# A change to a kernel

A Trainium2 kernel in raw Bass. Each change is traced through the code before it is run; then its result is given, and at the end why.

## The inputs

From the reference program:

~~~python
kernel_name = 'mk_adj_resnorm_d2_adj_r2_da5f37'
~~~

The reference program's inputs, by name, type and shape:

~~~text
x: float32 [6144, 128]
adj: float32 [6144, 6144]
L0_gnn_u: float32 [6144, 2]
L0_gnn_W1: float32 [128, 128]
L0_gnn_b1: float32 [128]
L0_gnn_W2: float32 [128, 128]
L0_gnn_b2: float32 [128]
L0_gnn_Wg: float32 [256, 128]
L0_gnn_bg: float32 [128]
L0_gnn_Wn: float32 [128, 2]
L0_gnn_bn: float32 [2]
L0_gnn_g_in: float32 [128]
L0_gnn_b_in: float32 [128]
L0_gnn_g_out: float32 [128]
L0_gnn_b_out: float32 [128]
L1_gnn_weight: float32 [128, 128]
L1_gnn_bias: float32 [128]
~~~

## The kernel

This version passes the check below. Parts that the changes do not touch are left out, as marked.

~~~python
from contextlib import ExitStack
import concourse.bass as bass
from concourse import mybir
F32 = mybir.dt.float32
F32R = mybir.dt.float32r
BF16 = mybir.dt.bfloat16
ALU = mybir.AluOpType
ACT = mybir.ActivationFunctionType
P = 128
BLK = 4
CW = BLK * P
GW = BLK * CW
HW = GW // 2
RING = 5
SPLITS = 4
AREA = 2 * CW
WHOLE_FIRST = {0: range(12)}
WHOLE_SECOND = ()
ADD_ON_PE = 4
SUBTRACT_ON_DVE = 4
ON_DVE_FROM = 11
LN_EPS = 1e-5
U_EPS = 1e-10
MIN_NORM = 1e-15
MIN_NORM2 = 1e-30
MAX_NORM = 0.996
ATANH_CLIP = 0.9999998807907104
ATANH_MAX_NORM = 3.1063027
SERIES_BELOW2 = 0.0025
def known(c):
    return max(0, c - 1 if c >= CLOSE else c - 2)
def first_layer_row(c, nch):
    both, single = list(range(known(c))), list(range(known(c), nch))
    out = []
    for k in range(nch):
        if (2 * (k + 1) * known(c) + nch) // (2 * nch) > (2 * k * known(c) + nch) // (2 * nch):
            out.append((c, both.pop(0), True, True))
        else:
            out.append((c, single.pop(0), True, False))
    return out
def second_layer(nch):
    a, b = nch - 2, nch - 1
    opening = ([(0, q) for q in range(a)] + [(1, q) for q in range(a)] + [(0, a), (1, a)]
               + [(2, q) for q in range(4)] + [(0, b)] + [(2, q) for q in range(4, 8)] + [(1, b)]
               + [(2, q) for q in range(8, nch)])
    rows, left = [0, 1, 2], list(range(3, nch))
    while left:
        rows.append(left.pop(0))
        if left:
            rows.append(left.pop())
    tiles = opening + [(c, q) for c in rows[3:] for q in range(known(c), nch)]
    return [(c, q, False, True) for c, q in tiles], rows
LATE = 6
STORE_AFTER = 15
RELOAD_AFTER = 4
CLOSE = 12
DVE_FIRST = {"m2m": (5, 0), "part": (4, 2), "gate": (3, 0), "q": (7, 0), "fuse": (9, 5), "stats1": (9, 7),
             "nm1": (10, 9), "resid": (10, 9), "curv0": (14, 3), "affine": (11, 10), "stats2": (13, 10),
             "curv1": (18, 13), "nm2": (14, 12), "curv2": (18, 13), "tc": (20, 15), "k": (20, 19), "beta": (22, 21),
             "xtl": (24, 22)}
ACT_FIRST = {"mx": (2, 0), "tq": (9, 2), "tanh": (9, 5), "y1": (13, 10), "x1": (19, 14), "x1t": (19, 21),
             "ln": (20, 16), "scale": (21, 21), "xth": (24, 23)}
PE_FIRST = {"l0": (2, 0), "tr": (14, 12), "mx": (21, 19)}
DVE_SECOND = {"take": 3, "floor": 7, "norms": 11, "add": 15, "mean": 18}
ACT_SECOND = {"relu": 7, "tanh": 14, "norm": 21}
PE_SECOND = {"turn": 2}
def split_homes(halves, nch):
    n2 = 2 * nch * nch
    pairs = {("ring", i): (0, n2 * 9) for i in range(SPLITS)}
    pairs.update({("early", i): (0, 2 * nch * (6 if i < 2 else 10)) for i in range(4)})
    pairs.update({("late", i): (n2, n2 * 9) for i in range(6)})
    free = {k: a for k, (a, b) in pairs.items()}
    home, wait, last = {}, {}, {}
    for m in halves:
        k = min((k for k in pairs if m < pairs[k][1]), key=lambda k: (free[k], k))
        home[m], wait[m] = k, free[k]
        free[k], last[k] = m + 1, m
    return home, wait, last
def build(nc, x, adjT, u, w1, b1, w2, b2, wg, bg, wn, bn, g_in, b_in, g_out, b_out, w_hyp, b_hyp, out):
    N = x.shape[0] * x.shape[1] // P
    NCH = N // CW
    NB = N // P
    assert NCH == 12
    again, ROWS = second_layer(NCH)
    TILES = [t for c in range(NCH) for t in first_layer_row(c, NCH)] + again
    NT = len(TILES)
    N2 = NCH * NCH
    ORDER = {c: o for o, c in enumerate(ROWS)}
    ENDS = [2 * (1 + max(n for n in range(N2, NT) if TILES[n][0] == c)) for c in ROWS]
    FIRST = {(c, l2): min(n for n, t in enumerate(TILES) if t[0] == c and t[3 if l2 else 2] and (n < N2 or known(c) == 0 or not l2))
             for c in range(NCH) for l2 in (False, True) if not l2 or known(c)}
    PART_ROWS = [c for c in range(NCH) if known(c)]
    LASTBOTH = {c: max(n for n in range(N2) if TILES[n][0] == c and TILES[n][3]) for c in PART_ROWS}
    START2 = {c: min(n for n in range(N2, NT) if TILES[n][0] == c) for c in range(NCH)}
    STOP2 = {c: max(n for n in range(N2, NT) if TILES[n][0] == c) for c in range(NCH)}
    WHOLE = {n for n, (c, q, l1, l2) in enumerate(TILES) if n < N2 and q in WHOLE_FIRST.get(c, ())
             or n >= N2 and q in WHOLE_SECOND}
    HALVES = [m for m in range(2 * NT) if m // 2 not in WHOLE]
    SPLIT_COUNT = {m: i + 1 for i, m in enumerate(HALVES)}
    HOME, FREE, LAST_USE = split_homes(HALVES, NCH)
    with ExitStack() as ctx:
        def sb(name, shape, dt=F32):
            return ctx.enter_context(nc.sbuf_tensor(name, shape, dt))
        A = sb("A", [P, RING, GW])
        AH = sb("AH", [P, SPLITS, HW], F32R)
        AL = sb("AL", [P, SPLITS, HW], F32R)
        FULL = sb("FULL", [P, 3, CW])
        XGH = sb("XGH", [P, N], F32R)
        XGL = sb("XGL", [P, N], F32R)
        XTH = sb("XTH", [P, N], F32R)
        XTL = sb("XTL", [P, N], F32R)
        PART = sb("PART", [P, len(PART_ROWS), CW])
        XR = sb("XR", [P, CW])
        XNT = sb("XNT", [P, CW])
        GB = sb("GB", [P, CW])
        TH = sb("TH", [P, CW])
        FU = sb("FU", [P, CW])
        X1 = sb("X1", [P, CW])
        X1T = sb("X1T", [P, CW])
        HY = sb("HY", [P, CW])
        JUNK = sb("JUNK", [P, 2 * CW], BF16)
        IW = sb("IW", [P, P + 2])
        ident = IW[:, 0:P]
        RX = sb("RX", [P, 2 * P])
        RS = sb("RS", [P, 3 * P])
        RM = sb("RM", [P, P + 1])
        GINC = sb("GINC", [P, 1])
        BINC = sb("BINC", [P, 1])
        GOUT = sb("GOUT", [P, P])
        BOUT = sb("BOUT", [P, P])
        HB = sb("HB", [P, P])
        HBC = sb("HBC", [P, 1])
        BNB = sb("BNB", [P, 2])
        BP = sb("BP", [P, CW], BF16)
        BR = sb("BR", [P, CW], BF16)
        ones = sb("ones", [P, P], BF16)
        NHALF = sb("NHALF", [P, 2 * BLK])
        NEG = sb("NEG", [P, BLK])
        B4 = PART[:, 0, :]
        WH = PART[:, 1, 0:P]
        U = sb("U", [P, NB * 2])
        LG = sb("LG", [P, 2, BLK, 2])
        TOP = sb("TOP", [P, 2, BLK])
        SM = sb("SM", [P, 2, BLK])
        GATE = sb("GATE", [P, NB])
        GATET = sb("GATET", [NB, P])
        BS = sb("BS", [P, BLK, 6])
        MVP = sb("MVP", [P, 3, BLK, 2])
        VP = sb("VP", [P, 3, BLK])
        RSP = sb("RSP", [P, 3, BLK])
        NMP = sb("NMP", [P, 3, BLK])
        MV1 = sb("MV1", [P, BLK, 2])
        MV2 = sb("MV2", [P, BLK, 2])
        MV3 = sb("MV3", [P, 2, BLK, 2])
        small = {n: sb("r_" + n, [P, BLK]) for n in (
            "v1", "rs1", "nm1", "v2", "rs2", "nm2", "sq",
            "m2", "pxy", "m2m", "minv", "t", "q", "th", "tq", "rsc", "x2", "w", "uu", "a", "b", "den", "num", "ax", "bw",
            "bb", "rk", "ra", "alpha", "beta")}
        pair = {n: sb("p_" + n, [P, 2 * BLK]) for n in ("n", "inv", "t", "tc", "ser", "la", "lb", "k")}
        SR = sb("SR", [P, 2, 2 * BLK])
        SINV = sb("SINV", [P, 2, 2 * BLK])
        third = {n: sb("e_" + n, [P, 2, BLK]) for n in ("w", "nr", "t", "th", "rc", "cf", "coef", "v", "rs", "nm")}
        y2 = sb("y2", [P, 1])
        hbs = sb("hbs", [P, 5])
        PS = ctx.enter_context(nc.psum_tensor("PS", [P, 8, CW], F32))
        E = PS[:, 4:8, :]
        xnt_dram = nc.dram_tensor("xnt_scratch", [NCH * P, CW], F32).ap()
        gate_dram = nc.dram_tensor("gate_scratch", [NCH, CW], F32).ap()
        x1_dram = nc.dram_tensor("x1_scratch", [NCH * P, CW], F32).ap()
        S = {}
        for name in (
                "ld0a", "ld0b", "ld1a", "ld1b", "ld2a", "ld2b", "ld3a", "ld3b", "ld4a", "ld4b",
                "hi", "lo", "used",
                "xin0", "xin1", "xin2", "urow", "norm_vecs", "weights", "vecs", "const", "ident_ready",
                "gum1", "gum2", "gumbel", "pre_v", "pre_rs", "pre_nm", "pre_y", "pre_tr", "pre_xt", "pre_x",
                "gate_arg", "gate_exp", "gates", "xgf", "xgh", "xgl", "gate_tr", "gate_rows", "gate_stored",
                "xnt_stored0", "xnt_stored1", "epi_in",
                "hb_sq", "hb_norm", "hb_tanh", "hb_ready", "y2_ready", "rm_psum", "rm_ready", "wt_scaled", "bias_ready",
                "s1_gated", "l0_mm", "tanh", "v1", "rs1", "nm1", "y1", "v2", "rs2", "nm2", "x1_ready", "x1_stored",
                "x1_tr", "x1t", "mx", "sq1", "m2m", "minv", "q", "tq", "n8", "inv8", "tc", "lns", "alphabeta", "scaled",
                "h", "xth", "xtl", "part_saved",
                "s2_taken", "s2_tr", "coef", "relu", "sq3", "s2max", "s2inv", "n3", "th3", "x1_back", "v3", "rs3", "nm3", "res",
                "res_stored", "dve_link", "pool_link"):
            S[name] = ctx.enter_context(nc.semaphore("s_" + name))
        block = ctx.enter_context(nc.Block())
        class Link:
            def __init__(self, eng, s, nop=False):
                self.eng, self.s, self.nop, self.n = eng, s, nop, 0
            def __call__(self, ins):
                self.n += 1
                ins.then_inc(self.s, 1)
                self.eng.wait_ge(self.s, self.n)
                if self.nop:
                    self.eng.nop(nofuse=True)
        def wait_n(eng, name, value):
            if value > 0:
                eng.wait_ge(S[name], value)
        def b4(ap):
            return ap.rearrange("p (o d) -> p o d", o=1).to_broadcast([P, BLK, P])
        def v4(ap):
            return ap.rearrange("p (b d) -> p b d", b=BLK)
        def blk(t):
            return slice(t * P, (t + 1) * P)
        def xcols(c):
            return slice(c * CW, (c + 1) * CW)
        XIN = (XR, FU, GB)
        YB = (TH, X1)
        XNTB = (XNT, X1T)
        TAKEN = (GB, XNT)
        RELU = (TH, HY)
        RESULT = (XR, X1T, FU, X1)
        def tbank(k):
            return PS[:, 4 + 3 * (k % 2), :]
        def xbanks(k):
            return PS[:, 5:7, :] if k % 2 == 0 else PS[:, 2:4, :]
        def xcell(k, t):
            return xbanks(k)[:, t // 2, (t % 2) * (P + 2):(t % 2) * (P + 2) + P + 2]
        def xlogits(k):
            return xbanks(k)[:, :, 0:2 * (P + 2)].rearrange("p b (i c) -> p b i c", c=P + 2)[:, :, :, P:P + 2]
        def gate_cols(k):
            return slice(k * BLK, (k + 1) * BLK)
        def area(m, ring, first_features, second_features):
            kind, i = HOME[m]
            if kind == "ring":
                return ring[:, i, :]
            at, features = (i + 2, second_features) if kind == "early" else (i, first_features)
            return features[:, at * AREA:(at + 1) * AREA]
        def high(m):
            return area(m, AH, XGH, XTH)
        def low(m):
            return area(m, AL, XGL, XTL)
        def whole(q):
            return FULL[:, q % 3, :]
        def rows_at(c):
            front = c - 1 if 1 <= c <= NCH else None
            back = c - 2 if 2 <= c <= NCH + 1 else None
            return front, back
        def first_places(table):
            out = {}
            for c in range(1, NCH + 2):
                for event, after in table.items():
                    out.setdefault(2 * NCH * c + after[c > LATE], []).append((event, c))
            return out
        def second_places(table):
            out = {}
            for o, end in enumerate(ENDS):
                for event, after in table.items():
                    out.setdefault(end + after, []).append((event, o))
            return out
        def last_place(*tables):
            return max(max(t) for t in tables) + 1
        @block.sync
        def _(sp):
            def load_x(k):
                if k >= 3:
                    sp.wait_ge(S["pre_y"], k - 2)
                sp.dma_start(XIN[k % 3][:, :], x[k * P:(k + 1) * P, :]).then_inc(S[f"xin{k % 3}"], 16)
            def store_xnt(k):
                sp.wait_ge(S["pre_xt"], k + 1)
                sp.dma_start(xnt_dram[k * P:(k + 1) * P, :], XNTB[k % 2][:, :]).then_inc(S[f"xnt_stored{k % 2}"], 16)
            def load_a(n):
                c, q = TILES[n][:2]
                row = (c * NCH + q) * P
                for h, name in enumerate("ab"):
                    if n >= RING:
                        if n - RING in WHOLE:
                            sp.wait_ge(S["used"], 2 * (n - RING) + h + 1)
                        else:
                            sp.wait_ge(S["lo"], SPLIT_COUNT[2 * (n - RING) + h])
                    sp.dma_start(A[:, n % RING, h * HW:(h + 1) * HW],
                                 adjT[row:row + P, h * HW:(h + 1) * HW]).then_inc(S[f"ld{n % RING}{name}"], 16)
            def load_front(f):
                wait_n(sp, "l0_mm", f)
                wait_n(sp, "v2", f)
                sp.dma_start(GB[:, :], gate_dram[f:f + 1, :].partition_broadcast(P)).then_inc(S["epi_in"], 16)
                sp.dma_start(XNT[:, :], xnt_dram[f * P:(f + 1) * P, :]).then_inc(S["epi_in"], 16)
                sp.dma_start(XR[:, :], x[f * P:(f + 1) * P, :]).then_inc(S["epi_in"], 16)
            def store_x1(f):
                sp.wait_ge(S["x1_ready"], f + 1)
                sp.dma_start(x1_dram[f * P:(f + 1) * P, :], X1[:, :]).then_inc(S["x1_stored"], 16)
            def reload(o):
                c = ROWS[o]
                if o == 0:
                    sp.wait_ge(S["x1_stored"], 16 * NCH)
                    sp.wait_ge(S["v2"], NCH)
                if o == 1:
                    sp.wait_ge(S["mx"], NCH)
                if o == 2:
                    sp.wait_ge(S["x1_ready"], NCH)
                if o == 3:
                    sp.wait_ge(S["x1_tr"], NCH)
                if o >= 4:
                    sp.wait_ge(S["res_stored"], 16 * (o - 3))
                sp.dma_start(RESULT[o % 4][:, :], x1_dram[c * P:(c + 1) * P, :]).then_inc(S["x1_back"], 16)
            def store(o):
                c = ROWS[o]
                sp.wait_ge(S["res"], o + 1)
                sp.dma_start(out[c * P:(c + 1) * P, :], RESULT[o % 4][:, :]).then_inc(S["res_stored"], 16)
            load_x(0)
            for t, v in ((GINC, g_in), (BINC, b_in)):
                sp.dma_start(t[:, :], v.rearrange("(p o) -> p o", o=1)).then_inc(S["norm_vecs"], 16)
            sp.dma_start(U[:, :], u).then_inc(S["urow"], 16)
            sp.dma_start(BNB[:, :], bn.partition_broadcast(P)).then_inc(S["urow"], 16)
            sp.dma_start(IW[:, P:P + 2], wn).then_inc(S["norm_vecs"], 16)
            load_x(1)
            load_x(2)
            load_a(0)
            for t, v in ((HB[:, :], b_hyp), (B4[:, 0:P], b1), (B4[:, P:2 * P], bg), (B4[:, 2 * P:3 * P], b2), (B4[:, 3 * P:], b1),
                         (GOUT[:, :], g_out), (BOUT[:, :], b_out)):
                sp.dma_start(t, v.partition_broadcast(P)).then_inc(S["vecs"], 16)
            sp.dma_start(HBC[:, :], b_hyp.rearrange("(p o) -> p o", o=1)).then_inc(S["vecs"], 16)
            for t, v in ((RX[:, 0:P], w1), (RX[:, P:2 * P], wg[0:P, :]), (RS[:, 0:P], w2),
                         (RS[:, P:2 * P], wg[P:2 * P, :]), (RS[:, 2 * P:3 * P], w2), (WH, w_hyp)):
                sp.dma_start(t, v).then_inc(S["weights"], 16)
            load_a(1)
            load_x(3)
            load_a(2)
            load_x(4)
            load_a(3)
            store_xnt(0)
            store_xnt(1)
            for n in range(4, NCH):
                store_xnt(n - 2)
                if n + 1 < NCH:
                    load_x(n + 1)
                load_a(n)
            for k in range(NCH - 2, NCH):
                store_xnt(k)
                load_a(k + 2)
            load_a(NCH + 2)
            for n in range(NCH + 3, NT):
                c, k = n // NCH, n % NCH
                if n == 16:
                    sp.wait_ge(S["gate_rows"], 1)
                    sp.dma_start(gate_dram.rearrange("c (t p) -> (c t) p", p=P), GATET[:, :]).then_inc(S["gate_stored"], 16)
                if n == 17:
                    sp.wait_ge(S["gate_stored"], 16)
                    sp.wait_ge(S["xnt_stored0"], 16 * (NCH // 2))
                    sp.wait_ge(S["xnt_stored1"], 16 * (NCH // 2))
                    load_front(0)
                if c >= 2 and c <= NCH + 1 and k == 0:
                    store_x1(c - 2)
                if 1 <= c < NCH and k == 10:
                    load_front(c)
                for o, end in enumerate(ENDS):
                    if n == end // 2 + STORE_AFTER:
                        store(o)
                    if n == end // 2 + RELOAD_AFTER:
                        reload(o)
                load_a(n)
            for o, end in enumerate(ENDS):
                if end // 2 + RELOAD_AFTER >= NT:
                    reload(o)
            for o, end in enumerate(ENDS):
                if end // 2 + STORE_AFTER >= NT:
                    store(o)
            sp.wait_ge(S["res_stored"], 16 * NCH)
        @block.gpsimd
        def _(pool):
            g = nc.gpsimd
            r = {k: v[:, :] for k, v in small.items()}
            link = Link(pool, S["pool_link"], nop=True)
            g.memset(ident, 0.0).then_inc(S["ident_ready"], 1)
            g.memset(ones[:, :], 1.0)
            g.memset(NHALF[:, :], -0.5)
            g.memset(NEG[:, :], -1.0)
            g.memset(BP[:, :], 0.0).then_inc(S["const"], 1)
            pool.wait_ge(S["ident_ready"], 1)
            g.affine_select(out=ident, in_=ident, compare_op=ALU.not_equal, fill=1.0, base=0,
                            pattern=[[-1, P]], channel_multiplier=1).then_inc(S["ident_ready"], 1)
            pool.wait_ge(S["const"], 1)
            def rstd_pre(k):
                pool.wait_ge(S["pre_v"], k + 1)
                pool.nop(nofuse=True)
                g.tensor_tensor(RSP[:, k % 3, :], VP[:, k % 3, :], NHALF[:, 0:BLK], ALU.pow).then_inc(S["pre_rs"], 1)
            for k in range(6):
                rstd_pre(k)
            pool.wait_ge(S["hb_sq"], 1)
            pool.nop(nofuse=True)
            link(g.tensor_scalar(hbs[:, 1:2], hbs[:, 0:1], MIN_NORM2, None, ALU.max))
            link(g.tensor_tensor(hbs[:, 2:3], hbs[:, 1:2], NHALF[:, 0:1], ALU.pow))
            g.tensor_tensor(hbs[:, 3:4], hbs[:, 1:2], hbs[:, 2:3], ALU.mult).then_inc(S["hb_norm"], 1)
            for k in range(6, 10):
                rstd_pre(k)
            pool.wait_ge(S["hb_tanh"], 1)
            pool.nop(nofuse=True)
            link(g.tensor_scalar(hbs[:, 4:5], hbs[:, 4:5], MAX_NORM, None, ALU.min))
            link(g.tensor_tensor(hbs[:, 4:5], hbs[:, 4:5], hbs[:, 2:3], ALU.mult))
            link(g.tensor_tensor(HB[:, :], HB[:, :], hbs[:, 4:5].to_broadcast([P, P]), ALU.mult))
            g.tensor_tensor(HBC[:, :], HBC[:, :], hbs[:, 4:5], ALU.mult).then_inc(S["hb_ready"], 1)
            for k in range(10, NCH):
                rstd_pre(k)
            def pow_half(after, count, dst, src, done):
                pool.wait_ge(S[after], count)
                pool.nop(nofuse=True)
                g.tensor_tensor(dst, src, NHALF[:, 0:src.shape[-1]], ALU.pow).then_inc(S[done], 1)
            def first(event, c):
                front, back = rows_at(c)
                if event == "m2m" and back is not None:
                    pow_half("m2m", back + 1, r["minv"], r["m2m"], "minv")
                if event == "stats1" and front is not None:
                    pow_half("v1", front + 1, r["rs1"], r["v1"], "rs1")
                if event == "stats2" and front is not None:
                    pow_half("v2", front + 1, r["rs2"], r["v2"], "rs2")
                if event == "curv2":
                    part = slice(0 if front is not None else BLK, 2 * BLK if back is not None else BLK)
                    pow_half("n8", c, pair["inv"][:, part], pair["n"][:, part], "inv8")
            def second(event, o):
                e = {k: t[:, o % 2, :] for k, t in third.items()}
                sr, sinv = SR[:, o % 2, :], SINV[:, o % 2, :]
                if event == "floor" and o >= ON_DVE_FROM:
                    pow_half("s2max", o + 1 - ON_DVE_FROM, sinv, sr, "s2inv")
                if event == "floor" and o < ON_DVE_FROM:
                    pool.wait_ge(S["sq3"], o + 1)
                    pool.nop(nofuse=True)
                    link(g.tensor_scalar(sr, sr, MIN_NORM2, None, ALU.max))
                    link(g.tensor_tensor(sinv, sr, NHALF[:, :], ALU.pow))
                    link(g.tensor_tensor(e["nr"], sinv[:, BLK:], sr[:, BLK:], ALU.mult))
                    link(g.tensor_scalar(e["w"], sinv[:, 0:BLK], ATANH_MAX_NORM, 1.0, ALU.mult, ALU.min))
                    link(g.tensor_tensor(e["nr"], e["nr"], e["w"], ALU.mult))
                    g.tensor_scalar(e["t"], e["nr"], MIN_NORM, None, ALU.max).then_inc(S["n3"], 1)
                    pool.wait_ge(S["n3"], o + 1)
                    pool.nop(nofuse=True)
                    link(g.tensor_tensor(e["rc"], e["t"], NEG[:, :], ALU.pow))
                    pool.wait_ge(S["th3"], o + 1)
                    pool.nop(nofuse=True)
                    link(g.tensor_scalar(e["cf"], e["th"], MAX_NORM, None, ALU.min))
                    link(g.tensor_tensor(e["cf"], e["cf"], e["rc"], ALU.mult))
                    g.tensor_tensor(e["coef"], e["cf"], e["w"], ALU.mult).then_inc(S["coef"], 1)
                if event == "add":
                    pow_half("v3", o + 1, e["rs"], e["v"], "rs3")
            events, results = first_places(DVE_FIRST), second_places(DVE_SECOND)
            for m in range(last_place(events, results)):
                for event, c in events.get(m, []):
                    first(event, c)
                for event, o in results.get(m, []):
                    second(event, o)
        @block.scalar
        def _(act):
            a = nc.scalar
            r = {k: v[:, :] for k, v in small.items()}
            act.wait_ge(S["gum1"], 1)
            a.activation(U[:, :], U[:, :], ACT.Ln).then_inc(S["gum2"], 1)
            act.wait_ge(S["gum1"], 2)
            a.activation(U[:, :], U[:, :], ACT.Ln).then_inc(S["gum2"], 1)
            def normalize(k):
                act.wait_ge(S["pre_nm"], k + 1)
                wait_n(act, "pre_tr", k - 1)
                for t in range(BLK):
                    last = a.activation(YB[k % 2][:, blk(t)], XIN[k % 3][:, blk(t)], ACT.Identity,
                                        bias=NMP[:, k % 3, t:t + 1], scale=RSP[:, k % 3, t:t + 1])
                last.then_inc(S["pre_y"], 1)
            def transposed(k):
                if k == 0:
                    act.wait_ge(S["norm_vecs"], 48)
                act.wait_ge(S["pre_tr"], k + 1)
                wait_n(act, "pre_x", k - 1)
                wait_n(act, f"xnt_stored{k % 2}", 16 * (k // 2))
                a.activation(XNTB[k % 2][:, :], tbank(k), ACT.Identity, bias=BINC[:, 0:1],
                             scale=GINC[:, 0:1]).then_inc(S["pre_xt"], 1)
            def gate_exp(k):
                act.wait_ge(S["gate_arg"], k + 1)
                a.activation(LG[:, k % 2, :, :], LG[:, k % 2, :, :], ACT.Exp).then_inc(S["gate_exp"], 1)
            def gated(k):
                act.wait_ge(S["gates"], k + 1)
                wait_n(act, "used", 2 * (k - 2))
                wait_n(act, "xgl", k - 2)
                for t in range(BLK):
                    last = a.activation(whole(k)[:, blk(t)], xcell(k, t)[:, 0:P], ACT.Copy,
                                        scale=GATE[:, k * BLK + t:k * BLK + t + 1])
                last.then_inc(S["xgf"], 1)
            def gated_high(k):
                act.wait_ge(S["xgf"], k + 1)
                a.activation(XGH[:, xcols(k)], whole(k), ACT.Copy).then_inc(S["xgh"], 1)
            def split_high(m):
                n, h = m // 2, m % 2
                if n in WHOLE:
                    return
                act.wait_ge(S[f"ld{n % RING}{'ab'[h]}"], 16 * (n // RING + 1))
                wait_n(act, "used", FREE[m])
                a.activation(high(m), A[:, n % RING, h * HW:(h + 1) * HW], ACT.Copy).then_inc(S["hi"], 1)
            def hyp_setup(k):
                if k == 1:
                    act.wait_ge(S["vecs"], 128)
                    a.activation(JUNK[:, 0:P], HB[:, :], ACT.Square, accum_out=hbs[:, 0:1]).then_inc(S["hb_sq"], 1)
                if k == 4:
                    act.wait_ge(S["hb_norm"], 1)
                    a.activation(hbs[:, 4:5], hbs[:, 3:4], ACT.Tanh).then_inc(S["hb_tanh"], 1)
                if k == 7:
                    act.wait_ge(S["hb_ready"], 1)
                    a.activation(JUNK[:, 0:P], HB[:, :], ACT.Square, accum_out=y2[:, 0:1]).then_inc(S["y2_ready"], 1)
            normalize(0)
            normalize(1)
            transposed(0)
            normalize(2)
            gate_exp(0)
            transposed(1)
            gated(0)
            gate_exp(1)
            for k in range(NCH):
                if k + 2 < NCH:
                    transposed(k + 2)
                if k + 1 < NCH:
                    gated(k + 1)
                if k + 3 < NCH:
                    normalize(k + 3)
                gated_high(k)
                if k + 2 < NCH:
                    gate_exp(k + 2)
                hyp_setup(k)
            act.wait_ge(S["gate_tr"], 1)
            a.activation(GATET[:, :], PS[0:NB, 7, 0:P], ACT.Copy).then_inc(S["gate_rows"], 1)
            def first(event, c):
                front, back = rows_at(c)
                if event == "mx" and back is not None:
                    act.wait_ge(S["mx"], back + 1)
                    wait_n(act, "xtl", back)
                    a.activation(v4(HY[:, :]), E[:, :, 0:P], ACT.Copy)
                    for t in range(BLK):
                        a.activation(JUNK[:, blk(t)], E[:, t, 0:P], ACT.Square, accum_out=small["m2"][:, t:t + 1])
                    a.activation(r["pxy"], E[:, :, P], ACT.Copy).then_inc(S["sq1"], 1)
                if event == "tq" and back is not None:
                    act.wait_ge(S["q"], back + 1)
                    a.activation(r["th"], r["q"], ACT.Tanh).then_inc(S["tq"], 1)
                if event == "tanh" and front is not None:
                    act.wait_ge(S["l0_mm"], front + 1)
                    a.activation(v4(TH[:, :]), E[:, :, P:2 * P], ACT.Tanh, scale=0.5).then_inc(S["tanh"], 1)
                if event == "y1" and front is not None:
                    act.wait_ge(S["nm1"], front + 1)
                    for t in range(BLK):
                        last = a.activation(FU[:, blk(t)], FU[:, blk(t)], ACT.Identity, bias=small["nm1"][:, t:t + 1],
                                            scale=small["rs1"][:, t:t + 1])
                    last.then_inc(S["y1"], 1)
                if event == "x1" and front is not None:
                    act.wait_ge(S["nm2"], front + 1)
                    wait_n(act, "x1_stored", 16 * front)
                    for t in range(BLK):
                        last = a.activation(X1[:, blk(t)], FU[:, blk(t)], ACT.Identity, bias=small["nm2"][:, t:t + 1],
                                            scale=small["rs2"][:, t:t + 1])
                    last.then_inc(S["x1_ready"], 1)
                if event == "x1t" and front is not None:
                    act.wait_ge(S["x1_tr"], front + 1)
                    a.activation(X1T[:, :], E[:, 0, :], ACT.Copy).then_inc(S["x1t"], 1)
                if event == "ln":
                    part = slice(0 if front is not None else BLK, 2 * BLK if back is not None else BLK)
                    act.wait_ge(S["tc"], c)
                    a.activation(pair["la"][:, part], pair["tc"][:, part], ACT.Ln, bias=1.0, scale=1.0)
                    a.activation(pair["lb"][:, part], pair["tc"][:, part], ACT.Ln, bias=1.0, scale=-1.0).then_inc(S["lns"], 1)
                if event == "scale" and back is not None:
                    act.wait_ge(S["alphabeta"], back + 1)
                    for t in range(BLK):
                        a.activation(HY[:, blk(t)], HY[:, blk(t)], ACT.Copy,
                                     scale=small["alpha"][:, t:t + 1]).then_inc(S["scaled"], 1)
                if event == "xth" and back is not None and back not in WHOLE_SECOND:
                    act.wait_ge(S["h"], back + 1)
                    act.wait_ge(S["used"], 2 * NCH * back)
                    a.activation(XTH[:, xcols(back)], HY[:, :], ACT.Copy).then_inc(S["xth"], 1)
            def result(event, o):
                i = o % 2
                if event == "relu":
                    act.wait_ge(S["s2_tr"], o + 1)
                    if o == 1:
                        act.wait_ge(S["h"], NCH)
                    wait_n(act, "v3", o - 1)
                    a.activation(RELU[i][:, :], E[:, i, :], ACT.Relu).then_inc(S["relu"], 1)
                    for t in range(BLK):
                        a.activation(JUNK[:, blk(t)], E[:, i, blk(t)], ACT.Square, accum_out=SR[:, i, t:t + 1])
                    act.wait_ge(S["relu"], o + 1)
                    for t in range(BLK):
                        last = a.activation(JUNK[:, blk(BLK + t)], RELU[i][:, blk(t)], ACT.Square, accum_out=SR[:, i, BLK + t:BLK + t + 1])
                    last.then_inc(S["sq3"], 1)
                if event == "tanh":
                    act.wait_ge(S["n3"], o + 1)
                    a.activation(third["th"][:, i, :], third["t"][:, i, :], ACT.Tanh).then_inc(S["th3"], 1)
                if event == "norm":
                    act.wait_ge(S["nm3"], o + 1)
                    for t in range(BLK):
                        last = a.activation(RESULT[o % 4][:, blk(t)], RESULT[o % 4][:, blk(t)], ACT.Identity,
                                            bias=third["nm"][:, i, t:t + 1], scale=third["rs"][:, i, t:t + 1])
                    last.then_inc(S["res"], 1)
            act.wait_ge(S["rm_psum"], 1)
            a.activation(RM[:, :], PS[:, 4, 0:P + 1], ACT.Copy).then_inc(S["rm_ready"], 1)
            events, results = first_places(ACT_FIRST), second_places(ACT_SECOND)
            for m in range(2 * NCH, max(2 * NT, last_place(events, results))):
                if m < 2 * NT:
                    split_high(m)
                for event, c in events.get(m, []):
                    first(event, c)
                for event, o in results.get(m, []):
                    result(event, o)
        @block.vector
        def _(dve):
            v = nc.vector
            r = {k: t[:, :] for k, t in small.items()}
            link = Link(dve, S["dve_link"])
            dve.wait_ge(S["urow"], 32)
            v.tensor_scalar(U[:, :], U[:, :], U_EPS, 1.0, ALU.max, ALU.min).then_inc(S["gum1"], 1)
            def stats(src, mv, var, done):
                for t in range(BLK):
                    last = v.bn_stats(BS[:, t, :], src[:, blk(t)])
                link(last)
                dve.nop(nofuse=True)
                for t in range(BLK):
                    last = v.bn_aggr(mv[:, t, :], BS[:, t, :])
                link(last)
                v.tensor_scalar(var, mv[:, :, 1], LN_EPS, None, ALU.add).then_inc(S[done], 1)
            def neg_mean(mv, rs, nm, done):
                v.scalar_tensor_tensor(out=nm, in0=mv[:, :, 0], scalar=-1.0, in1=rs, op0=ALU.mult,
                                       op1=ALU.mult).then_inc(S[done], 1)
            def stats_pre(k):
                dve.wait_ge(S[f"xin{k % 3}"], 16 * (k // 3 + 1))
                wait_n(dve, "pre_rs", k - 2)
                stats(XIN[k % 3], MVP[:, k % 3, :, :], VP[:, k % 3, :], "pre_v")
            def neg_mean_pre(k):
                dve.wait_ge(S["pre_rs"], k + 1)
                wait_n(dve, "pre_y", k - 2)
                neg_mean(MVP[:, k % 3, :, :], RSP[:, k % 3, :], NMP[:, k % 3, :], "pre_nm")
            def gate_begin(k):
                lg, top = LG[:, k % 2, :, :], TOP[:, k % 2, :]
                dve.wait_ge(S["pre_x"], k + 1)
                link(v.tensor_tensor(lg.rearrange("p (b i) c -> p b i c", b=2), xlogits(k),
                                     U[:, k * 2 * BLK:(k + 1) * 2 * BLK].rearrange("p (b i c) -> p b i c", b=2, c=2), ALU.add))
                link(v.tensor_tensor(top, lg[:, :, 0], lg[:, :, 1], ALU.max))
                v.tensor_tensor(lg, lg, top.rearrange("p (b o) -> p b o", o=1).to_broadcast([P, BLK, 2]),
                                ALU.subtract).then_inc(S["gate_arg"], 1)
            def gate_end(k):
                lg, top, sm, gate = LG[:, k % 2, :, :], TOP[:, k % 2, :], SM[:, k % 2, :], GATE[:, gate_cols(k)]
                dve.wait_ge(S["gate_exp"], k + 1)
                link(v.tensor_tensor(sm, lg[:, :, 0], lg[:, :, 1], ALU.add))
                link(v.reciprocal(sm, sm))
                link(v.tensor_tensor(lg, lg, sm.rearrange("p (b o) -> p b o", o=1).to_broadcast([P, BLK, 2]), ALU.mult))
                link(v.tensor_tensor(top, lg[:, :, 1], lg[:, :, 0], ALU.is_gt))
                link(v.tensor_tensor(top, top, lg[:, :, 1], ALU.add))
                v.tensor_tensor(gate, top, lg[:, :, 1], ALU.subtract).then_inc(S["gates"], 1)
            def gated_low(k):
                dve.wait_ge(S["xgh"], k + 1)
                v.tensor_tensor(XGL[:, xcols(k)], whole(k), XGH[:, xcols(k)].bitcast(F32),
                                ALU.subtract).then_inc(S["xgl"], 1)
            def split_low(m):
                n, h = m // 2, m % 2
                if n in WHOLE:
                    return
                dve.wait_ge(S["hi"], SPLIT_COUNT[m])
                v.tensor_tensor(low(m), A[:, n % RING, h * HW:(h + 1) * HW], high(m).bitcast(F32),
                                ALU.subtract).then_inc(S["lo"], 1)
            def prepare():
                dve.wait_ge(S["weights"], 16 * 6)
                v.tensor_scalar(RX[:, 0:P], RX[:, 0:P], 0.5, None, ALU.mult)
                v.tensor_scalar(RS[:, 0:P], RS[:, 0:P], -0.5, None, ALU.mult).then_inc(S["wt_scaled"], 1)
                dve.wait_ge(S["vecs"], 128)
                dve.wait_ge(S["const"], 1)
                link(v.tensor_tensor(B4[:, 0:P], B4[:, 0:P], B4[:, 2 * P:3 * P], ALU.subtract))
                v.tensor_scalar(B4[:, 0:P], B4[:, 0:P], 0.5, None, ALU.mult)
                link(v.tensor_scalar(B4[:, 3 * P:], B4[:, 3 * P:], 0.5, None, ALU.mult))
                for row in (0, 32):
                    v.tensor_copy(BP[row:row + 1, :], B4[row:row + 1, :])
                    link(v.tensor_copy(BR[:, :], B4[:, :]))
                    link(v.tensor_tensor(B4[:, :], B4[:, :], BR[:, :], ALU.subtract))
                v.tensor_copy(BP[64:65, :], B4[64:65, :]).then_inc(S["bias_ready"], 1)
            stats_pre(0)
            dve.wait_ge(S["gum2"], 1)
            v.tensor_scalar(U[:, :], U[:, :], -1.0, U_EPS, ALU.mult, ALU.add).then_inc(S["gum1"], 1)
            stats_pre(1)
            neg_mean_pre(0)
            dve.wait_ge(S["gum2"], 2)
            v.scalar_tensor_tensor(out=U[:, :].rearrange("p (b k) -> p b k", k=2),
                                   in0=U[:, :].rearrange("p (b k) -> p b k", k=2), scalar=-1.0,
                                   in1=BNB[:, :].rearrange("p (o k) -> p o k", o=1).to_broadcast([P, NB, 2]),
                                   op0=ALU.mult, op1=ALU.add).then_inc(S["gumbel"], 1)
            stats_pre(2)
            neg_mean_pre(1)
# ... lines 672 to 715 left out
            def first(event, c):
# ... lines 717 to 734 left out
                if event == "fuse" and front is not None:
                    dve.wait_ge(S["tanh"], front + 1)
                    link(v.scalar_tensor_tensor(out=v4(FU[:, :]), in0=v4(TH[:, :]), scalar=1.0, in1=E[:, :, 0:P],
                                                op0=ALU.add, op1=ALU.mult))
# ... lines 739 to 808 left out
            def result(event, o):
                i, c = o % 2, ROWS[o]
                e = {k: t[:, i, :] for k, t in third.items()}
                if event == "take":
                    dve.wait_ge(S["used"], ENDS[o])
                    wait_n(dve, "s2_tr", o - 1)
                    acc = PS[:, o % 4, :]
# ... lines 816 to 828 left out
                if event == "add":
# ... lines 830 to 838 left out
                    for t in range(BLK):
                        last = v.scalar_tensor_tensor(out=RESULT[o % 4][:, blk(t)], in0=RELU[i][:, blk(t)],
                                                      scalar=e["coef"][:, t:t + 1], in1=RESULT[o % 4][:, blk(t)],
                                                      op0=ALU.mult, op1=ALU.add)
                    link(last)
                    stats(RESULT[o % 4], MV3[:, i, :, :], e["v"], "v3")
                if event == "mean":
                    dve.wait_ge(S["rs3"], o + 1)
                    wait_n(dve, "res", o - 1)
                    neg_mean(MV3[:, i, :, :], e["rs"], e["nm"], "nm3")
            events, results = first_places(DVE_FIRST), second_places(DVE_SECOND)
            for m in range(2 * NCH, max(2 * NT, last_place(events, results))):
                if m < 2 * NT:
                    split_low(m)
                for event, c in events.get(m, []):
# ... lines 854 to 857 left out
        def _(pe):
# ... lines 859 to 861 left out
            def transposes(k):
                pe.wait_ge(S["pre_y"], k + 1)
                wait_n(pe, "pre_xt", k - 1)
                for t in range(BLK):
                    last = p.transpose(tbank(k)[:, blk(t)], YB[k % 2][:, blk(t)], ident)
                last.then_inc(S["pre_tr"], 1)
            def rows_and_logits(k):
                pe.wait_ge(S["pre_xt"], k + 1)
                wait_n(pe, "xgf", k - 1)
                for t in range(BLK):
                    last = p.matmul(xcell(k, t), XNTB[k % 2][:, blk(t)], IW[:, :], start=True, stop=True)
                last.then_inc(S["pre_x"], 1)
            def product(acc, hi, lo, q, t, m, start, stop):
                st = slice(q * CW + t * P, q * CW + (t + 1) * P)
                if m // 2 in WHOLE:
                    return p.matmul(acc, whole(q)[:, blk(t)], A[:, m // 2 % RING, t * CW:(t + 1) * CW], start=start, stop=stop)
                mv = slice((t % 2) * CW, (t % 2 + 1) * CW)
                p.matmul(acc, hi[:, st], high(m)[:, mv], start=start, stop=False)
                p.matmul(acc, hi[:, st], low(m)[:, mv], start=False, stop=False)
                return p.matmul(acc, lo[:, st], high(m)[:, mv], start=False, stop=stop)
# ... lines 882 to 976 left out
            def turn(o):
                i = o % 2
                pe.wait_ge(S["s2_taken"], o + 1)
                if o < 2:
                    pe.wait_ge(S["sq1"], NCH)
                else:
                    pe.wait_ge(S["sq3"], o - 1)
                for t in range(BLK):
                    last = p.transpose(E[:, i, blk(t)], TAKEN[i][:, blk(t)], ident)
                last.then_inc(S["s2_tr"], 1)
            events, results = first_places(PE_FIRST), second_places(PE_SECOND)
            for m in range(2 * NCH, max(2 * NT, last_place(events, results))):
                if m < 2 * NT:
                    half(m)
                for event, c in events.get(m, []):
# ... lines 992 to 994 left out
_INS = ["x", "adjT", "u", "w1", "b1", "w2", "b2", "wg", "bg", "wn", "bn", "g_in", "b_in", "g_out", "b_out",
        "w_hyp", "b_hyp"]
def kernel(**inputs):
# ... lines 998 to 1014 left out
    for name in _INS:
        a = np.ascontiguousarray(host[name])
        arrays[f"in_{name}_dram"] = a
        args.append(nc.dram_tensor(f"in_{name}_dram", a.shape, mybir.dt.from_np(a.dtype), kind="ExternalInput").ap())
    args.append(nc.dram_tensor("out_0_dram", (nch * P, CW), F32, kind="ExternalOutput").ap())
# ... lines 1020 to 1024 left out
~~~

## The check

Each version is built for the chip and then run in the instruction-level simulator with its race detector on. The run must end, and the outputs must be finite and agree with the reference within bounds. A version can fail by a data race, a semaphore race, a deadlock, NaN or inf, wrong values, a read of memory that it has not written, or a refusal by the build. The simulator fills memory that was never written with NaN and refuses most reads of bytes that still belong to an earlier tile. The race detector takes semaphore waits and drains, with what follows from them, as order. Queue order serves between TensorE's matmuls and transposes, except in the row-tile case below; on another engine it does not order a compute instruction's write after an earlier compute instruction's read, whatever the distance. It also counts as data races, when nothing orders them, two engines on one PSUM bank and 32-partition quadrant, reads included; two matmuls from different row tiles of one tiling mode into one bank and quadrant; and two Pool instructions in which different Q7 cores both read or both write the same 16 partitions, the cores being counted from each operand's start partition. A wait on an engine's compute instruction covers its earlier compute instructions. Most reads of SBUF or PSUM bytes last written under another tensor's name are refused, padding included.

## Change 1, to the kernel above

~~~diff
--- before.py
+++ after.py
@@ -51,7 +51,6 @@
     tiles = opening + [(c, q) for c in rows[3:] for q in range(known(c), nch)]
     return [(c, q, False, True) for c, q in tiles], rows
 LATE = 6
-STORE_AFTER = 15
 RELOAD_AFTER = 4
 CLOSE = 12
 DVE_FIRST = {"m2m": (5, 0), "part": (4, 2), "gate": (3, 0), "q": (7, 0), "fuse": (9, 5), "stats1": (9, 7),
@@ -62,7 +61,7 @@
              "ln": (20, 16), "scale": (21, 21), "xth": (24, 23)}
 PE_FIRST = {"l0": (2, 0), "tr": (14, 12), "mx": (21, 19)}
 DVE_SECOND = {"take": 3, "floor": 7, "norms": 11, "add": 15, "mean": 18}
-ACT_SECOND = {"relu": 7, "tanh": 14, "norm": 21}
+ACT_SECOND = {"relu": 7, "tanh": 14, "norm": 21, "store": 22}
 PE_SECOND = {"turn": 2}
 def split_homes(halves, nch):
     n2 = 2 * nch * nch
@@ -180,7 +179,7 @@
                 "x1_tr", "x1t", "mx", "sq1", "m2m", "minv", "q", "tq", "n8", "inv8", "tc", "lns", "alphabeta", "scaled",
                 "h", "xth", "xtl", "part_saved",
                 "s2_taken", "s2_tr", "coef", "relu", "sq3", "s2max", "s2inv", "n3", "th3", "x1_back", "v3", "rs3", "nm3", "res",
-                "res_stored", "dve_link", "pool_link"):
+                "res_stored0", "res_stored1", "res_stored2", "res_stored3", "dve_link", "pool_link"):
             S[name] = ctx.enter_context(nc.semaphore("s_" + name))
         block = ctx.enter_context(nc.Block())
         class Link:
@@ -290,12 +289,8 @@
                 if o == 3:
                     sp.wait_ge(S["x1_tr"], NCH)
                 if o >= 4:
-                    sp.wait_ge(S["res_stored"], 16 * (o - 3))
+                    sp.wait_ge(S[f"res_stored{o % 4}"], 16 * (o // 4))
                 sp.dma_start(RESULT[o % 4][:, :], x1_dram[c * P:(c + 1) * P, :]).then_inc(S["x1_back"], 16)
-            def store(o):
-                c = ROWS[o]
-                sp.wait_ge(S["res"], o + 1)
-                sp.dma_start(out[c * P:(c + 1) * P, :], RESULT[o % 4][:, :]).then_inc(S["res_stored"], 16)
             load_x(0)
             for t, v in ((GINC, g_in), (BINC, b_in)):
                 sp.dma_start(t[:, :], v.rearrange("(p o) -> p o", o=1)).then_inc(S["norm_vecs"], 16)
@@ -343,18 +338,14 @@
                 if 1 <= c < NCH and k == 10:
                     load_front(c)
                 for o, end in enumerate(ENDS):
-                    if n == end // 2 + STORE_AFTER:
-                        store(o)
                     if n == end // 2 + RELOAD_AFTER:
                         reload(o)
                 load_a(n)
             for o, end in enumerate(ENDS):
                 if end // 2 + RELOAD_AFTER >= NT:
                     reload(o)
-            for o, end in enumerate(ENDS):
-                if end // 2 + STORE_AFTER >= NT:
-                    store(o)
-            sp.wait_ge(S["res_stored"], 16 * NCH)
+            for i in range(4):
+                sp.wait_ge(S[f"res_stored{i}"], 16 * NCH // 4)
         @block.gpsimd
         def _(pool):
             g = nc.gpsimd
@@ -578,6 +569,10 @@
                         last = a.activation(RESULT[o % 4][:, blk(t)], RESULT[o % 4][:, blk(t)], ACT.Identity,
                                             bias=third["nm"][:, i, t:t + 1], scale=third["rs"][:, i, t:t + 1])
                     last.then_inc(S["res"], 1)
+                if event == "store":
+                    c = ROWS[o]
+                    act.wait_ge(S["res"], o + 1)
+                    act.dma_start(out[c * P:(c + 1) * P, :], RESULT[o % 4][:, :]).then_inc(S[f"res_stored{o % 4}"], 16)
             act.wait_ge(S["rm_psum"], 1)
             a.activation(RM[:, :], PS[:, 4, 0:P + 1], ACT.Copy).then_inc(S["rm_ready"], 1)
             events, results = first_places(ACT_FIRST), second_places(ACT_SECOND)
~~~

### Trace

1. The hunks, in order.
- `STORE_AFTER` is removed; only the sync queue used it.
- `ACT_SECOND` gains `"store": 22`, one place after `"norm": 21`.
- `res_stored` becomes `res_stored0..3`, three more semaphores.
- `reload(o)` for o >= 4 waits on `res_stored{o % 4}` >= `16 * (o // 4)`; `store(o)` leaves the sync queue with its wait on `res`.
- Both `store(o)` call sites go; the final wait becomes four waits of `16 * NCH // 4`.
- ScalarE `result` gains `store`: wait `res >= o + 1`, then `act.dma_start(out[...], RESULT[o % 4])`, +16 on `res_stored{o % 4}`. Buffers: `RESULT = (XR, X1T, FU, X1)`, `out`. No PSUM operand changes.

2. Legality. The Trainium skill, page "DMA: Bandwidth & Descriptors", states that a DMA issued from ACT is HWDGE like one from SP, and that casts and accumulation need GpSimd. This copy is fp32 [128, 512] SBUF to fp32 DRAM, neither cast nor accumulate. The semaphore list holds roughly 95 names after the change, against 256 in hardware; the Trainium skill does not say how many the builder hands out. The printed code has no remaining use of `res_stored` or `STORE_AFTER`; parts of `result`, `first` and `half` are left out and are not judged.

3. Numbers. NCH = 12, CLOSE = 12, so `known(c) = max(0, c - 2)`: rows 0..2 have 12 second-layer tiles, row c >= 3 has 14 - c. ROWS = [0, 1, 2, 3, 11, 4, 10, 5, 9, 6, 8, 7]. The opening has 36 tiles, n = 144..179. Within it: 20 tiles, then (0,10), (1,10) at 164, 165, (2,0..3) at 166..169, (0,11) at 170, (2,4..7) at 171..174, (1,11) at 175, (2,8..11) at 176..179. The following row lengths are 11, 3, 10, 4, 9, 5, 8, 6, 7, total 63, NT = 243. ENDS/2 = 171, 176, 180, 191, 194, 204, 208, 217, 222, 230, 236, 243; ENDS = 342, 352, 360, 382, 388, 408, 416, 434, 444, 460, 472, 486.

4. Counts. Slot i receives stores o = i, i+4, i+8, three each, 48 in all. `16 * NCH // 4` parses as (16 * 12) // 4 = 48, which matches. `reload(4)` waits `res_stored0 >= 16` (store 0), `reload(8)` waits `res_stored0 >= 32` (stores 0, 4), `reload(11)` waits `res_stored3 >= 32` (stores 3, 7). Can the wait for 16 be filled by store 4? Store 4 follows norm(4), which needs `nm3 >= 5`, which follows the `add` on the reloaded `RESULT[0]`, so it comes after `reload(4)`; the `x1_back` wait itself lies in the left-out lines 830 to 838. One DMA at a time is in flight per new semaphore. The ScalarE loop runs to `last_place`, 486 + 22 + 1 = 509, so store(11) at m = 508 is emitted.

5. The read of `RESULT[o % 4]` by the store. The four norm activations end in `last.then_inc(S["res"], 1)`; `act.wait_ge(S["res"], o + 1)` stands before the DMA, norm(o) is at ENDS[o] + 21, earlier on the same queue, so the wait is satisfiable and covers all four blocks. The next writer, `reload(o + 4)`, waits on that store's completion. Rows of `out` are disjoint since ROWS is a permutation.

6. Deadlock question. `reload(o + 4)` stands on SP at n = ENDS[o+4]/2 + 4, before `load_a(n)`; store(o) stands on ScalarE after `split_high(ENDS[o] + 22)`, tile ENDS[o]/2 + 11, whose load must precede the reload. o = 0: tile 182 against n = 198. o = 3: 202 against 221. o = 4: 205 against 226. o = 7: 228 against the tail after `load_a(242)`. The store lies earlier in every pair, and its chain (add at +15, mean at +18, `reload(o)` at +4 tiles) lies earlier still. No cycle forms.

7. Waits that left the sync queue. Before, `store(o)` at n = ENDS[o]/2 + 15 made SP wait `res >= o + 1`, and `reload(o)` waited for `res_stored >= 16 * (o - 3)`. Who leaned on the first? `load_a(n)` has its own waits on `lo` and `used`. Reloads 0..3 carry their own waits on `x1_stored`, `v2`, `mx`, `x1_ready`, `x1_tr`. `reload(3)` at n = 195 followed store(0), (1), (2) at 186, 191, 195; `reload(4)` at 198 followed the same; `reload(5)` at 208 followed store(3) at 206.

8. The shared `x1_back`. All reloads add 16 to one semaphore. The same DMA page warns that with two DMAs in flight on one semaphore, a wait can be filled by the later one's early increments. So is `reload(o)` ordered after reload(o-1) has been waited for? Positions of reloads: n = 175, 180, 184, 195, 198, 208, 212, 221, 226, 234, 240, tail. add(o) stands on VectorE at m = ENDS[o] + 15: 357, 367, 375, 397, 403, 423, 431, 449, 459, 475, 487, 501. SP learns VectorE's progress through `load_a(n - 1)`, which waits `lo` for halves up to 2(n - 6) + 1. For `reload(1)` at 180 that is m = 349, below add(0) at 357. So in the passing code reloads 0 and 1 already have no printed order against add(0), and likewise `reload(4)` (m = 385) against add(3) at 397.

9. Which orders did the removed waits supply? `reload(3)` at 195: old SP knew `res >= 3`, since for o = 2 `store(2)` precedes it in the same trip, hence add(2) done. New knowledge: `load_a(194)` waits `lo` of m = 379, and split_low(379) follows add(2)'s wait at m = 375 on VectorE's queue; covered. `reload(5)` at 208: `lo` of 405 against add(4) at 403; covered. `reload(7)` at 221: 431, and split_low(431) precedes the events of m = 431, so add(6) is not covered by `lo`. Old SP at 221 knew store(5) at 219, `res >= 6`, add(5) only, and store(6) came at 223. Add(5) at 423 is covered by 431 now. `reload(6)` at 212: old knew store(4) at 209, add(4) at 403; `lo` of 413 covers it. `reload(8)` at 226: old store(6) at 223, add(6) at 431; `lo` 441. `reload(9)` at 234: old store(7) at 232, add(7) 449; `lo` 457. `reload(10)` at 240: old store(8) at 237, add(8) 459; `lo` 469. `reload(11)`: old had the same store(8); `lo` 475. `reload(4)`: add(2) at 375, `lo` 385. Every order on `x1_back` waits that the old stores gave is still given through `lo`.

10. Neighbours on ScalarE. The store follows `split_high(m)` and shares no bytes with it; for these neighbours the self-wait on `res` only stalls. There are no DMA transposes, so the second issuing queue has nothing to corrupt. Kernel end: SP waits for all twelve stores.

11. Weighing. No fault was traced to a failure. The riskiest new access is the ScalarE-issued read of `RESULT[o % 4]`, closed before by `act.wait_ge(S["res"], o + 1)` and after by `sp.wait_ge(S[f"res_stored{o % 4}"], 16 * (o // 4))`. The remaining exposure is the shared `x1_back`, whose wait is left out and whose printed ordering is not weakened. The forecast is a pass.

Verdict before the run: it passes the check (chance of passing: 85 in 100).

### Result

The version passed the check.

## Why change 1 passed

A near version failed with a semaphore race:

~~~text
SemaphoreRace: SP (I-995) waits for semaphore $197 s_res_stored >= 16, which can be met by Activation (I-3534) (incremented it to 16) and also by Activation (I-3618) (incremented it to 48): on hardware the wait may pass after either.
~~~

From that version to this one:

~~~diff
--- before.py
+++ after.py
@@ -180,5 +180,5 @@
                 "h", "xth", "xtl", "part_saved",
                 "s2_taken", "s2_tr", "coef", "relu", "sq3", "s2max", "s2inv", "n3", "th3", "x1_back", "v3", "rs3", "nm3", "res",
-                "res_stored", "dve_link", "pool_link"):
+                "res_stored0", "res_stored1", "res_stored2", "res_stored3", "dve_link", "pool_link"):
             S[name] = ctx.enter_context(nc.semaphore("s_" + name))
         block = ctx.enter_context(nc.Block())
@@ -290,5 +290,5 @@
                     sp.wait_ge(S["x1_tr"], NCH)
                 if o >= 4:
-                    sp.wait_ge(S["res_stored"], 16 * (o - 3))
+                    sp.wait_ge(S[f"res_stored{o % 4}"], 16 * (o // 4))
                 sp.dma_start(RESULT[o % 4][:, :], x1_dram[c * P:(c + 1) * P, :]).then_inc(S["x1_back"], 16)
             load_x(0)
@@ -345,5 +345,6 @@
                 if end // 2 + RELOAD_AFTER >= NT:
                     reload(o)
-            sp.wait_ge(S["res_stored"], 16 * NCH)
+            for i in range(4):
+                sp.wait_ge(S[f"res_stored{i}"], 16 * NCH // 4)
         @block.gpsimd
         def _(pool):
@@ -572,5 +573,5 @@
                     c = ROWS[o]
                     act.wait_ge(S["res"], o + 1)
-                    act.dma_start(out[c * P:(c + 1) * P, :], RESULT[o % 4][:, :]).then_inc(S["res_stored"], 16)
+                    act.dma_start(out[c * P:(c + 1) * P, :], RESULT[o % 4][:, :]).then_inc(S[f"res_stored{o % 4}"], 16)
             act.wait_ge(S["rm_psum"], 1)
             a.activation(RM[:, :], PS[:, 4, 0:P + 1], ACT.Copy).then_inc(S["rm_ready"], 1)
~~~

The weak spot is `reload(o)` overwriting `RESULT[o % 4]` while store(o-4) still reads it. `sp.wait_ge(S[f"res_stored{o % 4}"], 16 * (o // 4))` closes it. Each slot has its own semaphore, and store(o) comes after `reload(o)`, through left-out `add` waits, so only store(o-4) can complete that count.

The rule comes from the Trainium skill, "DMA: Bandwidth & Descriptors": two DMAs in flight on one semaphore can fill each other's count, and its advice is one semaphore per in-flight slot. The message agrees.

The near version kept one `res_stored`. `reload(4)` at n = 198 waits for 16 (I-995), while ScalarE places stores 0, 1 and 2 at m = 364, 374 and 382 with no wait between their completions. I-3534 (16) and I-3618 (48) are likely stores 0 and 2.

The original kernel has the same wait, with stores at n = 186, 191 and 195 before it. No earlier printed wait on `res_stored` stands before it there. The visible difference is that SP itself issued those stores. Why the detector accepted that is not shown.

The shared `x1_back`, the trace's remaining doubt, stands in the passing version too; chip not run.

The trace in hindsight. Step 4 decided it: one store in flight per `res_stored{o % 4}`, with steps 5 and 6 closing the read and the deadlock question.

Step 2 is false in "roughly 95 names": the list holds 100 before and 103 after. The build accepted them.

Step 10 is false in "The store follows `split_high(m)`" for stores 10 and 11: m = 494 and 508 lie past 2 * NT = 486.

Step 4's chain from `reload(4)` to store 4, and steps 8 and 9, rested on the left-out `x1_back` wait. The pass settles that doubt for the simulator only. Step 7 placed stores 0, 1 and 2 before `reload(4)` in the old kernel, but the trace never asked whether all three could fill the old shared `res_stored` count of 16.

To carry over. When DMA stores move to another issuing queue, list for each wait on their semaphore every DMA that can be in flight at that point. A partial count is safe where every increment that the wait does not count is ordered after the wait or after the increments that it counts, as with one semaphore per buffer slot.
